# Loading of the stacked LoRA up-projection factors into their SBUF staging buffer on the Pool DMA queue

A Trainium2 kernel in raw Bass, reviewed for correctness before it was run.

## The reference

~~~python
import numpy as np
import jax
import jax.numpy as jnp
def _softmax(x, axis=-1):
    return jax.nn.softmax(x, axis=axis)
def _gelu(x):
    return jax.nn.gelu(x, approximate=True)
def _silu(x):
    return jax.nn.silu(x)
def _sigmoid(x):
    return jax.nn.sigmoid(x)
def _layernorm(x, axis=-1, eps=1e-05):
    m = jnp.mean(x, axis=axis, keepdims=True)
    v = jnp.var(x, axis=axis, keepdims=True)
    return (x - m) / jnp.sqrt(v + eps)
def _scatter_add(tgt, idx, src, axis=0):
    return tgt.at[idx].add(src)
def _segment_sum(src, seg, n):
    return jax.ops.segment_sum(src, seg, n)
kernel_name = 'mk_adaln_attn_ffn_d1_seqx_r8_e214e0'
def setup_inputs(seed: int=0):
    np.random.seed(seed)
    _w = jnp.asarray
    def _rec_inputs():
        import jax
        import jax.numpy as jnp
        _rk = jax.random.key(seed)
        x = -0.000125 + 0.9999 * jax.random.normal(jax.random.fold_in(_rk, 1), (8, 128, 512), jnp.float32)
        _lenS = 128 - jax.random.randint(jax.random.fold_in(_rk, 7), (8,), 0, max(1, 128 // 4) + 1, jnp.int32)
        _lenS2 = 128 - jax.random.randint(jax.random.fold_in(_rk, 8), (8,), 0, max(1, 128 // 4) + 1, jnp.int32)
        itok_B_0_7 = jax.random.randint(jax.random.fold_in(_rk, 11), (8,), 0, 8, jnp.int32)
        itok_B_0_23 = jax.random.randint(jax.random.fold_in(_rk, 12), (8,), 0, 24, jnp.int32)
        return (x, itok_B_0_7, itok_B_0_23)
    x, itok_B_0_7, itok_B_0_23 = _rec_inputs()
    def _L0_cond_setup():
        import jax, jax.numpy as jnp
        import numpy as np
        TOP_K = 2
        LANG_BIAS = 5.0
        SCALING = 32.0 / 16.0
        LANGUAGE_PAD_ID = -1
        key = jax.random.key(seed)
        ks = jax.random.split(key, 6)
        B, T, D, O, E, R = (4, 256, 512, 512, 8, 16)
        x = jax.random.normal(ks[0], (B, T, D), dtype=jnp.float32)
        language_ids = jax.random.randint(ks[1], (B,), 0, E).astype(jnp.int64)
        W = jax.random.normal(ks[2], (O, D), dtype=jnp.float32) * (1.0 / np.sqrt(D))
        Wr = jax.random.normal(ks[3], (E, D), dtype=jnp.float32) * (1.0 / np.sqrt(D))
        A = jax.random.normal(ks[4], (E, R, D), dtype=jnp.float32) * (1.0 / np.sqrt(D))
        Bm = jax.random.normal(ks[5], (O, R), dtype=jnp.float32) * 0.0
        Bm = jnp.broadcast_to(Bm, (E, O, R)) + jax.random.normal(ks[5], (E, O, R), dtype=jnp.float32) * 0.02
        return {'x': x, 'language_ids': language_ids, 'W': W, 'Wr': Wr, 'A': A, 'B': Bm}
    _L0_cond_all = _L0_cond_setup()
    _L0_cond_in = {k: v for k, v in _L0_cond_all.items() if k in ('W', 'Wr', 'A', 'B')}
    del _L0_cond_all
    def _L0_attn_setup():
        import jax, jax.numpy as jnp
        import numpy as np
        B, T, H, S, F, G = (2, 256, 512, 128, 1248, 6)
        GRAD_ORDER_MIN = 4
        THD = 2.5
        key = jax.random.key(seed)
        ks = jax.random.split(key, 9)
        sc = 0.02
        hidden_states = jax.random.normal(ks[0], (B, T, H), jnp.float32)
        up_w = jax.random.normal(ks[1], (S, H), jnp.float32) * sc
        gate_w = jax.random.normal(ks[2], (S, H), jnp.float32) / np.sqrt(H)
        local_point = jax.random.normal(ks[3], (S,), jnp.float32)
        local_approx_output = jax.random.normal(ks[4], (H, S), jnp.float32) * sc
        fuse_weight = jax.random.normal(ks[5], (H, S, G), jnp.float32) * sc
        discount_factor = jnp.asarray(np.cumsum(np.log(np.arange(1, G + 1, dtype=np.float64))), jnp.float32)
        ffn_gate_w = jax.random.normal(ks[6], (F, H), jnp.float32) * sc
        ffn_up_w = jax.random.normal(ks[7], (F, H), jnp.float32) * sc
        ffn_down_w = jax.random.normal(ks[8], (H, F), jnp.float32) * sc
        return {'hidden_states': hidden_states, 'up_w': up_w, 'gate_w': gate_w, 'local_point': local_point, 'local_approx_output': local_approx_output, 'fuse_weight': fuse_weight, 'discount_factor': discount_factor, 'ffn_gate_w': ffn_gate_w, 'ffn_up_w': ffn_up_w, 'ffn_down_w': ffn_down_w}
    _L0_attn_all = _L0_attn_setup()
    _L0_attn_in = {k: v for k, v in _L0_attn_all.items() if k in ('up_w', 'gate_w', 'local_point', 'local_approx_output', 'fuse_weight', 'discount_factor', 'ffn_gate_w', 'ffn_up_w', 'ffn_down_w')}
    del _L0_attn_all
    def _L0_cond2_setup():
        import jax, jax.numpy as jnp
        import numpy as np
        R = 16
        ALPHA = 32
        SCALING = ALPHA / R
        SLOTS = 32
        IN_F = 512
        OUT_F = 512
        B, T = (8, 128)
        key = jax.random.key(seed)
        k1, k2, k3, k4, k5, k6 = jax.random.split(key, 6)
        x = jax.random.normal(k1, (B, T, IN_F), dtype=jnp.float32)
        adapter_mapping = jax.random.randint(k2, (B,), 0, SLOTS, dtype=jnp.int32)
        W = jax.random.normal(k3, (OUT_F, IN_F), dtype=jnp.float32) * 0.02
        b = jax.random.normal(k4, (OUT_F,), dtype=jnp.float32) * 0.02
        lora_As = jax.random.normal(k5, (SLOTS, IN_F, R), dtype=jnp.float32) * 0.02
        lora_Bs = jax.random.normal(k6, (SLOTS, R, OUT_F), dtype=jnp.float32) * 0.02
        return {'x': x, 'adapter_mapping': adapter_mapping, 'W': W, 'b': b, 'lora_As': lora_As, 'lora_Bs': lora_Bs}
    _L0_cond2_all = _L0_cond2_setup()
    _L0_cond2_in = {k: v for k, v in _L0_cond2_all.items() if k in ('W', 'b', 'lora_As', 'lora_Bs')}
    del _L0_cond2_all
    def _L0_ffn_setup():
        import jax, jax.numpy as jnp
        import numpy as np
        DIM = 512
        HID = 1376
        R = 16
        SCALING = 32.0 / 16.0
        def _lora_linear(x, w, a, b):
            base = jnp.einsum('bsd,od->bso', x, w)
            low = jnp.einsum('bsr,or->bso', jnp.einsum('bsd,rd->bsr', x, a), b)
            return base + low * SCALING
        key = jax.random.key(seed)
        ks = jax.random.split(key, 10)
        s_in = 1.0 / np.sqrt(DIM)
        s_hid = 1.0 / np.sqrt(HID)
        return {'x': jax.random.normal(ks[0], (4, 256, DIM), jnp.float32), 'w1': jax.random.normal(ks[1], (HID, DIM), jnp.float32) * s_in, 'w3': jax.random.normal(ks[2], (HID, DIM), jnp.float32) * s_in, 'w2': jax.random.normal(ks[3], (DIM, HID), jnp.float32) * s_hid, 'lora_A1': jax.random.normal(ks[4], (R, DIM), jnp.float32) * s_in, 'lora_B1': jax.random.normal(ks[5], (HID, R), jnp.float32) * 0.02, 'lora_A3': jax.random.normal(ks[6], (R, DIM), jnp.float32) * s_in, 'lora_B3': jax.random.normal(ks[7], (HID, R), jnp.float32) * 0.02, 'lora_A2': jax.random.normal(ks[8], (R, HID), jnp.float32) * s_hid, 'lora_B2': jax.random.normal(ks[9], (DIM, R), jnp.float32) * 0.02}
    _L0_ffn_all = _L0_ffn_setup()
    _L0_ffn_in = {k: v for k, v in _L0_ffn_all.items() if k in ('w1', 'w3', 'w2', 'lora_A1', 'lora_B1', 'lora_A3', 'lora_B3', 'lora_A2', 'lora_B2')}
    del _L0_ffn_all
    return {'x': x, 'itok_B_0_7': itok_B_0_7, 'itok_B_0_23': itok_B_0_23, 'L0_cond_W': _L0_cond_in['W'], 'L0_cond_Wr': _L0_cond_in['Wr'], 'L0_cond_A': _L0_cond_in['A'], 'L0_cond_B': _L0_cond_in['B'], 'L0_attn_up_w': _L0_attn_in['up_w'], 'L0_attn_gate_w': _L0_attn_in['gate_w'], 'L0_attn_local_point': _L0_attn_in['local_point'], 'L0_attn_local_approx_output': _L0_attn_in['local_approx_output'], 'L0_attn_fuse_weight': _L0_attn_in['fuse_weight'], 'L0_attn_discount_factor': _L0_attn_in['discount_factor'], 'L0_attn_ffn_gate_w': _L0_attn_in['ffn_gate_w'], 'L0_attn_ffn_up_w': _L0_attn_in['ffn_up_w'], 'L0_attn_ffn_down_w': _L0_attn_in['ffn_down_w'], 'L0_cond2_W': _L0_cond2_in['W'], 'L0_cond2_b': _L0_cond2_in['b'], 'L0_cond2_lora_As': _L0_cond2_in['lora_As'], 'L0_cond2_lora_Bs': _L0_cond2_in['lora_Bs'], 'L0_ffn_w1': _L0_ffn_in['w1'], 'L0_ffn_w3': _L0_ffn_in['w3'], 'L0_ffn_w2': _L0_ffn_in['w2'], 'L0_ffn_lora_A1': _L0_ffn_in['lora_A1'], 'L0_ffn_lora_B1': _L0_ffn_in['lora_B1'], 'L0_ffn_lora_A3': _L0_ffn_in['lora_A3'], 'L0_ffn_lora_B3': _L0_ffn_in['lora_B3'], 'L0_ffn_lora_A2': _L0_ffn_in['lora_A2'], 'L0_ffn_lora_B2': _L0_ffn_in['lora_B2']}
def reference(x, itok_B_0_7, itok_B_0_23, L0_cond_W, L0_cond_Wr, L0_cond_A, L0_cond_B, L0_attn_up_w, L0_attn_gate_w, L0_attn_local_point, L0_attn_local_approx_output, L0_attn_fuse_weight, L0_attn_discount_factor, L0_attn_ffn_gate_w, L0_attn_ffn_up_w, L0_attn_ffn_down_w, L0_cond2_W, L0_cond2_b, L0_cond2_lora_As, L0_cond2_lora_Bs, L0_ffn_w1, L0_ffn_w3, L0_ffn_w2, L0_ffn_lora_A1, L0_ffn_lora_B1, L0_ffn_lora_A3, L0_ffn_lora_B3, L0_ffn_lora_A2, L0_ffn_lora_B2):
    import jax
    import jax.numpy as jnp
    def _L0_cond_ref(x, language_ids, W, Wr, A, B):
        import jax, jax.numpy as jnp
        import numpy as np
        TOP_K = 2
        LANG_BIAS = 5.0
        SCALING = 32.0 / 16.0
        LANGUAGE_PAD_ID = -1
        base = jnp.einsum('btd,od->bto', x, W)
        E = Wr.shape[0]
        logits = jnp.einsum('btd,ed->bte', x.astype(jnp.float32), Wr.astype(jnp.float32))
        expert_targets = language_ids
        valid = expert_targets >= 0
        tgt = jnp.where(valid, expert_targets, 0)
        bias = jax.nn.one_hot(tgt, E, dtype=logits.dtype) * LANG_BIAS
        bias = jnp.where(valid[:, None], bias, 0.0)
        logits = logits + bias[:, None, :]
        topw, topi = jax.lax.top_k(logits, TOP_K)
        weights = jax.nn.softmax(topw, axis=-1)
        gates = jnp.sum(jax.nn.one_hot(topi, E, dtype=weights.dtype) * weights[..., None], axis=-2)
        gates = gates.astype(x.dtype)
        h = jnp.einsum('btd,erd->bter', x, A)
        lora_out = jnp.einsum('bter,bte,eor->bto', h, gates, B)
        return base + SCALING * lora_out
    def _L0_attn_ref(hidden_states, up_w, gate_w, local_point, local_approx_output, fuse_weight, discount_factor, ffn_gate_w, ffn_up_w, ffn_down_w):
        import jax, jax.numpy as jnp
        import numpy as np
        B, T, H, S, F, G = (2, 256, 512, 128, 1248, 6)
        GRAD_ORDER_MIN = 4
        THD = 2.5
        approx_up = hidden_states @ up_w.T
        gate_pre = hidden_states @ gate_w.T
        delta = gate_pre - local_point
        neg_factor = jnp.where(delta > 0, 1.0, -1.0).astype(hidden_states.dtype)
        delta_abs = jnp.abs(delta)
        log_delta = jnp.log(delta_abs)
        keep = (delta_abs <= THD).astype(hidden_states.dtype)
        approx_out = approx_up @ local_approx_output.T
        for idx in range(G):
            m = idx + 1
            dterm = jnp.exp(log_delta * m - discount_factor[idx])
            if m % 2 == 1:
                dterm = dterm * neg_factor
            tmp = dterm * approx_up
            if m > GRAD_ORDER_MIN:
                tmp = tmp * keep
            approx_out = approx_out + tmp @ fuse_weight[:, :, idx].T
        ffn_out = jax.nn.silu(hidden_states @ ffn_gate_w.T) * (hidden_states @ ffn_up_w.T) @ ffn_down_w.T
        return approx_out + ffn_out
    def _L0_cond2_ref(x, adapter_mapping, W, b, lora_As, lora_Bs):
        import jax, jax.numpy as jnp
        import numpy as np
        R = 16
        ALPHA = 32
        SCALING = ALPHA / R
        SLOTS = 32
        IN_F = 512
        OUT_F = 512
        B, T = (8, 128)
        base_out = jnp.einsum('bti,oi->bto', x, W) + b
        A = lora_As[adapter_mapping]
        Bm = lora_Bs[adapter_mapping]
        lora_h = jnp.einsum('bti,bir->btr', x, A)
        lora_out = jnp.einsum('btr,bro->bto', lora_h, Bm)
        return base_out + lora_out * SCALING
    def _L0_ffn_ref(x, w1, w3, w2, lora_A1, lora_B1, lora_A3, lora_B3, lora_A2, lora_B2):
        import jax, jax.numpy as jnp
        import numpy as np
        DIM = 512
        HID = 1376
        R = 16
        SCALING = 32.0 / 16.0
        def _lora_linear(x, w, a, b):
            base = jnp.einsum('bsd,od->bso', x, w)
            low = jnp.einsum('bsr,or->bso', jnp.einsum('bsd,rd->bsr', x, a), b)
            return base + low * SCALING
        h1 = _lora_linear(x, w1, lora_A1, lora_B1)
        h3 = _lora_linear(x, w3, lora_A3, lora_B3)
        g = jax.nn.silu(h1) * h3
        return _lora_linear(g, w2, lora_A2, lora_B2)
    x = x + _L0_attn_ref(_L0_cond_ref(x, itok_B_0_7, L0_cond_W, L0_cond_Wr, L0_cond_A, L0_cond_B), L0_attn_up_w, L0_attn_gate_w, L0_attn_local_point, L0_attn_local_approx_output, L0_attn_fuse_weight, L0_attn_discount_factor, L0_attn_ffn_gate_w, L0_attn_ffn_up_w, L0_attn_ffn_down_w)
    x = x + _L0_ffn_ref(_L0_cond2_ref(x, itok_B_0_23, L0_cond2_W, L0_cond2_b, L0_cond2_lora_As, L0_cond2_lora_Bs), L0_ffn_w1, L0_ffn_w3, L0_ffn_w2, L0_ffn_lora_A1, L0_ffn_lora_B1, L0_ffn_lora_A3, L0_ffn_lora_B3, L0_ffn_lora_A2, L0_ffn_lora_B2)
    return x
_drawn_inputs = setup_inputs
def setup_inputs(seed=0):
    import zlib
    import numpy as np
    out = dict(_drawn_inputs(seed))
    spreads = {}
    factors = {'L0_cond_Wr': 7.215,
     'L0_cond2_b': 8.0,
     'L0_ffn_lora_A1': 2.835,
     'L0_ffn_lora_B1': 2.826,
     'L0_ffn_lora_A3': 2.938,
     'L0_ffn_lora_B3': 2.912,
     'L0_ffn_lora_A2': 2.891,
     'L0_ffn_lora_B2': 2.897}
    for name, (base, spread) in spreads.items():
        noise = np.random.default_rng([zlib.crc32(name.encode()), seed]).standard_normal(out[name].shape)
        drawn = base * np.exp(spread * noise) if base else spread * noise
        out[name] = jnp.asarray(drawn.astype(out[name].dtype))
    for name, factor in factors.items():
        out[name] = (out[name] * factor).astype(out[name].dtype)
    return out
~~~

## The kernel before

This version passed the check below.

Parts that the change does not touch are left out, as marked.

~~~python
from contextlib import ExitStack
import concourse.bass as bass
from concourse import mybir
ALU = mybir.AluOpType
ACT = mybir.ActivationFunctionType
AX = mybir.AxisListType
F32 = mybir.dt.float32
F32R = mybir.dt.float32r
I32 = mybir.dt.int32
BF16 = mybir.dt.bfloat16
P = 128
BATCH, SEQ, D = 8, 128, 512
TOKENS = BATCH * SEQ
HALVES = 2
N = TOKENS // HALVES
TILES = N // P
KC = D // P
EXPERTS, RANK = 8, 16
SLOTS = 32
ORDERS = 6
THD = 2.5
F1, F2 = 1248, 1376
C1, C2 = -(-F1 // P), -(-F2 // P)
SCALING = 2.0
LANG_BIAS = 5.0
BIG = 3.0e38
P_CW = 0
P_CA = P_CW + KC
P_CB = P_CA + 1
P_UP = P_CB + 1
P_GATE = P_UP + 1
P_AP = P_GATE + 1
P_FFN = P_AP + 1 + ORDERS
PHASES = (((0, 5), (5, 5)), ((0, 6), (6, 5)))
CLASSIC = (0, 2)
RING = 4
WARM = 39
KS = 96
LO_A = slice(64, 96)
LO_B = slice(32, 64)
SU_LOADS = 6
S2_B = 3 * D
KB = TILES * RANK
TOP, BOTTOM = slice(0, KB), slice(KB, 2 * KB)
S_WR = 0
S_LP = S_WR + KC * EXPERTS
S_B2 = S_LP + 1
S_DISC = S_B2 + KC
S_REV = S_DISC + ORDERS
S_IOTA = S_REV + EXPERTS
S_MASK = S_IOTA + EXPERTS
S_ID = S_MASK + TILES
S_COLS = S_ID + P
FIRST = ([("x", 0, 0), ("w", 0, 0)] + [("x", 0, c) for c in range(1, KC)]
         + [("w", 0, 1), ("x", 1, 0), ("x", 1, 1), ("w", 0, 2), ("x", 1, 2), ("x", 1, 3), ("w", 0, 3)])
OUTPUTS = ([(0, c, slice(0, N), KC + c) for c in range(KC)] + [(1, c, slice(0, N), c) for c in range(KC - 1)]
           + [(1, KC - 1, slice(0, N // 2), KC - 1), (1, KC - 1, slice(N // 2, N), KC)])
SLOT = [p % RING for p in range(P_FFN)]
P_CHUNK, P_HALF, P_FULL = ([], []), [], []
# ... lines 60 to 75 left out
PIECES = len(SLOT)
PLANE = 7 * 256
# ... lines 78 to 81 left out
RAWS = {"A11": (0, 2816), "A21": (256, 2560), "A12": (512, 2304), "A22": (768, 2048)}
SUMS = {"S1": 1024, "S2": 1280, "S3": 1536, "S4": 1792}
OPERAND = {"A11": (0, 1536), "A12": (256, 1280), "A22": (512, 1024),
# ... lines 85 to 87 left out
BANK_A, BANK_B, BANK_C, BANK_E = (2, 4), (3, 5), 1, 0
PASS = ((0, 2, 3, 1), (0, 4, 5, 1))
# ... lines 90 to 95 left out
def build(nc, x, ids_b, slot_ids, small, pieces, lora_a, lora_b, stk_up, out):
    with ExitStack() as ctx:
        def sb(name, shape, dt=F32):
            return ctx.enter_context(nc.sbuf_tensor(name, shape, dt))
        def sem(name):
            return ctx.enter_context(nc.semaphore(name))
        AT = 16512
        SLOT_BYTES = 2 * N * 4
        HT_AT, G_AT = AT, AT + 14 * SLOT_BYTES
        sb("arena", [P, 26 * SLOT_BYTES // 4])
        HT = nc.alloc_sbuf_tensor_at("HT", [P, 7, 2, 2, N], F32R, offset=HT_AT)
        G = nc.alloc_sbuf_tensor_at("G", [P, 12, 2, N], F32R, offset=G_AT)
        HF = nc.alloc_sbuf_tensor_at("HF", [P, HALVES, KC, N], F32, offset=HT_AT + T2 * 2 * SLOT_BYTES)
        HF2 = [nc.alloc_sbuf_tensor_at(f"HF2{g}", [P, 2, N], F32, offset=G_AT + g * SLOT_BYTES) for g in (5, 7, 9, 11)]
        X = sb("X", [P, HALVES, KC, N])
        WU = sb("WU", [P, 2, 2, PLANE], F32R)
        DW = sb("DW", [P, 2, 2, N], F32R)
        raw = sb("raw", [P, 6, N])
        T = sb("T", [P, 8, N])
        ga_raw = sb("ga_raw", [P, BATCH * KC * RANK])
        S13 = sb("S13", [KS, D], F32R)
        S2 = sb("S2", [KS, 4 * D], F32R)
        SU = sb("SU", [KS, 4 * P], F32R)
        su_raw = sb("su_raw", [KS, 4 * P])
        WR = sb("WR", [P, KC, 2, EXPERTS], F32R)
        sm = sb("sm", [P, S_COLS])
        idb = sb("idb", [P, BATCH], I32)
        idf = sb("idf", [P, BATCH])
        slot_i = sb("slot_i", [1, BATCH], I32)
        slot_f = sb("slot_f", [1, 3, BATCH])
        slot_ok = sb("slot_ok", [1, BATCH], I32)
        warm = sb("warm", [P, P], BF16)
        unused = sb("unused", [P, 1])
        coef = sb("coef", [P, ORDERS])
        lang = sb("lang", [P, BATCH, EXPERTS])
        lg = sb("lg", [P, BATCH, EXPERTS])
        lg2 = sb("lg2", [P, BATCH, EXPERTS])
        eq = sb("eq", [P, 2, BATCH, EXPERTS])
        one1 = sb("one1", [P, BATCH, EXPERTS])
        one2 = sb("one2", [P, BATCH, EXPERTS])
        col = sb("col", [P, 8, BATCH])
        PS = ctx.enter_context(nc.psum_tensor("PS", [P, 8, N], F32))
        PB = [PS[:, i, :] for i in range(8)]
        raw_flat = raw[:].rearrange("p a n -> p (a n)")
        wu_flat = WU[:].rearrange("p a b n -> p (a b n)")
        def wu_at(k):
            return wu_flat[:, k:k + 2 * N].rearrange("p (b n) -> p b n", b=2)
        XS = [[HT[:, T2 + k // 2, k % 2] for k in range(KC)], [G[:, KC + k] for k in range(KC)]]
        CW = [G[:, k] for k in range(KC)]
        CA, CB, UPW, GATEW = G[:, 8], G[:, 9], DW[:, 0], DW[:, 1]
        GATED = [G[:, 10], G[:, 11]]
        APW = [wu_at(2 * N * m) for m in range(ORDERS + 1)]
        TERM = [[G[:, 2 * m + h] if m < ORDERS else DW[:, h] for m in range(ORDERS + 1)] for h in range(HALVES)]
        H = [[HT[:, (B11, B21)[c // 2], c % 2] for c in range(KC)], [HT[:, (B12, B22)[c // 2], c % 2] for c in range(KC)]]
        XS2 = [[HT[:, T1 + k // 2, k % 2] for k in range(KC)], [HT[:, T3, 0], HT[:, T3, 1], G[:, 10], G[:, 11]]]
        W2 = [G[:, 2 * k] for k in range(KC)]
        A2S = G[:, 8]
        B2S = DW
        MASKED = [wu_at(0), wu_at(2 * N)]
        gb_raw = T[:, 6:8, :]
        LT = T[0:2 * EXPERTS, 6:8, :]
        HFQ = [{B11: HF[:, 0, 0:2], B21: HF[:, 0, 2:4], B12: HF[:, 1, 0:2], B22: HF[:, 1, 2:4]},
               {B11: HF2[0][:], B21: HF2[1][:], B12: HF2[2][:], B22: HF2[3][:]}]
        LOGITS, LOWB, GATEST = (0, 2), (1, 6), (2, 0)
        LOGITST = LOGITS[0]
        BASE1 = ((3, 7, 4, 5), (0, 1, 2, 3))
        UPB, GATEB = (4, 6), (5, 7)
        APB = ((0, 1, 2, 3), (4, 5, 6, 7))
        CLASSB = (((0, 1), (2, 3)), ((4, 5), (0, 1)))
        DOWNB = ((4, 5, 6, 7), (0, 1, 2, 3))
        LOW2B = (4, 1)
        MERGEB = (6, 7, 6, 7, 0)
        BASE2 = ((5, 6, 7, 0), (2, 3, 4, 5))
        x_in = [[sem(f"x_in{h}{c}") for c in range(KC)] for h in range(HALVES)]
        small_in = sem("small_in")
        ids_in = sem("ids_in")
        slots_in = sem("slots_in")
        raw_in = [sem(f"raw_in{s}") for s in range(RING)]
        lora_a_in, lora_b_in = sem("lora_a_in"), sem("lora_b_in")
        su_in = sem("su_in")
        out_done = sem("out_done")
        warm_ready = sem("warm_ready")
        logits_t_done = sem("logits_t_done")
        logits_done = sem("logits_done")
        low_done = sem("low_done")
        gates_t_done = sem("gates_t_done")
        base_done = sem("base_done")
        upgate_done = sem("upgate_done")
        order_done = sem("order_done")
        approx_done = sem("approx_done")
        p1_done, p2_done, p3_done, p4_done = sem("p1_done"), sem("p2_done"), sem("p3_done"), sem("p4_done")
        p5_done, p6_done, p7_done = sem("p5_done"), sem("p6_done"), sem("p7_done")
        classic_done = sem("classic_done")
        half_read = sem("half_read")
        pass_done = sem("pass_done")
        down1_done, down2_done = sem("down1_done"), sem("down2_done")
        merge_done = sem("merge_done")
        hi_first = sem("hi_first")
        stacked_low = sem("stacked_low")
        hi_w = sem("hi_w")
        hi_x = sem("hi_x")
        hi_wr = sem("hi_wr")
        hi_low = sem("hi_low")
        hi_base = sem("hi_base")
        hi_term = sem("hi_term")
        hi_t = sem("hi_t")
        hi_g = sem("hi_g")
        silu = [sem("silu0"), sem("silu1")]
        copied_ab, copied_bc, copied_e = sem("copied_ab"), sem("copied_bc"), sem("copied_e")
        hi_x1 = sem("hi_x1")
        hi_lora = sem("hi_lora")
        hi_su = sem("hi_su")
        coef_done = sem("coef_done")
        logits_copied = sem("logits_copied")
        exp_done = sem("exp_done")
        gates_copied = sem("gates_copied")
        abs_done = sem("abs_done")
        wr_ready = sem("wr_ready")
        lang_done = sem("lang_done")
        slots_ok = sem("slots_ok")
        first_ready = sem("first_ready")
        w_ready = sem("w_ready")
        x_ready = sem("x_ready")
        low_mul = sem("low_mul")
        low_ready = sem("low_ready")
        base_ready = sem("base_ready")
        logits_read = sem("logits_read")
        gap_done = sem("gap_done")
        gates_done = sem("gates_done")
        delta_done = sem("delta_done")
        term_mul = sem("term_mul")
        term_ready = sem("term_ready")
        res_added = sem("res_added")
        t_made = sem("t_made")
        t_ready = sem("t_ready")
        sums_done = sem("sums_done")
        added_b, added_d = sem("added_b"), sem("added_d")
        g_mul = [sem("g_mul0"), sem("g_mul1")]
        g_ready = sem("g_ready")
        pass_added = sem("pass_added")
        x1_done = sem("x1_done")
        x1_ready = sem("x1_ready")
        lora_ready = sem("lora_ready")
        su_ready = sem("su_ready")
        merged = sem("merged")
        out_ready = sem("out_ready")
        dve_step = sem("dve_step")
        def f32(ap):
            return ap.bitcast(F32)
        def raw_slot(p):
            k = (0, 1, 4, 5)[SLOT[p]]
            return raw[:, k, :]
        def raw_count(p):
            return 16 * SLOT[:p + 1].count(SLOT[p])
        def before_in_slot(p):
            return max(q for q in range(p) if SLOT[q] == SLOT[p])
        def term_count(h, m):
            return 2 * (m - 1) + h + 1
        def split_count(h, m):
            return 2 * h + m + 1 if m < 2 else 2 * m + h + 1
        def a2_part(h, part):
            return A2S[:, h, :].rearrange("p (k a b r) -> p k a b r", k=KC, a=2, b=TILES)[:, :, part]
        def a2_raw(h):
            return (ga_raw[:, h * KC * KB:(h + 1) * KC * KB]
                    .rearrange("p (b k r) -> p k b r", k=KC, b=TILES))
        def fast(s, c):
            return c if s == 0 else C1 + c - CLASSIC[1]
        def unit(s, c):
            return C1 * s + c
        def merge_of(c):
            return c if c < 6 else 12 + (c - 6)
        MERGE_HALF, MERGE_FULL = 6, 17
        def par(s, c):
            return place(s, c)[1] % 2
        def wu_set(s, c):
            return (par(s, c) + s) % 2
        def wu_prior(s, c):
            ph, i, _ = place(s, c)
            return c - 2 if i >= 2 or place(s, c - 1)[1] % 2 == 1 else (c - 1 if i == 0 else c - 3)
        def g_pair(s, c, part):
            i = place(s, c)[1]
            return G[:, 2 * i:2 * i + 2, part, :]
        def g_of(s, c, h):
            return G[:, 2 * place(s, c)[1] + h]
        def full_w(s, j):
            return DW[:, j] if j < 2 else wu_at(2 * PLANE * (1 - s) + 2 * N * (j - 2))
        block = ctx.enter_context(nc.Block())
        @block.sync
        def _(sp):
            for kind, h, c in FIRST:
                if kind == "x":
                    sp.dma_start(X[:, h, c, :], x[h, c]).then_inc(x_in[h][c], 16)
                else:
                    sp.dma_start(raw_slot(P_CW + c), pieces[P_CW + c]).then_inc(raw_in[SLOT[P_CW + c]], 16)
            for p in range(RING, PIECES):
                sp.wait_ge(w_ready, before_in_slot(p) + 1)
                sp.dma_start(raw_slot(p), pieces[p]).then_inc(raw_in[SLOT[p]], 16)
            for n, (h, c, cols, _) in enumerate(OUTPUTS):
                sp.wait_ge(out_ready, n + 1)
                sp.dma_start(out[h, c, :, cols], X[:, h, c, cols]).then_inc(out_done, 16)
            sp.wait_ge(out_done, 16 * len(OUTPUTS))
        @block.gpsimd
        def _(pool):
            pool.dma_start(sm[:], small).then_inc(small_in, 16)
            pool.dma_start(idb[:], ids_b).then_inc(ids_in, 16)
            pool.dma_start(slot_i[:], slot_ids).then_inc(slots_in, 16)
            pool.wait_ge(slots_ok, 1)
            for b in range(BATCH):
                s = pool.value_load(slot_ok[0:1, b:b + 1], min_val=0, max_val=SLOTS - 1)
                pool.dma_start(ga_raw[:, b * KC * RANK:(b + 1) * KC * RANK], lora_a[s]).then_inc(lora_a_in, 16)
            pool.dma_start(su_raw[:], stk_up[0]).then_inc(su_in, 16)
            pool.wait_ge(t_ready, 4)
            for b in range(BATCH):
                s = pool.value_load(slot_ok[0:1, b:b + 1], min_val=0, max_val=SLOTS - 1)
                for row in (b % TILES * RANK, KB + b % TILES * RANK):
                    pool.dma_start(gb_raw[row:row + RANK, b // TILES, :], lora_b[s]).then_inc(lora_b_in, 16)
            for q in range(1, SU_LOADS):
                pool.wait_ge(su_ready, q)
                pool.dma_start(su_raw[:], stk_up[q]).then_inc(su_in, 16)
        @block.scalar
        def _(act):
            def copy(o, i):
                return nc.scalar.activation(o, i, ACT.Copy)
            def x_hi(h, c):
                act.wait_ge(x_in[h][c], 16)
                copy(XS[h][c][:, 0, :], X[:, h, c, :]).then_inc(hi_x, 1)
            def w_hi(p, dst):
                act.wait_ge(raw_in[SLOT[p]], raw_count(p))
                copy(dst[:, 0, :], raw_slot(p)).then_inc(hi_w, 1)
            def gate_low(h):
                act.wait_ge(low_mul, h + 1)
                copy(GATED[h][:, 0, :], T[:, 2 + h, :]).then_inc(hi_low, 1)
            def base_hi(h, c):
                act.wait_ge(base_done, KC * h + c + 1)
                hi = copy(H[h][c][:, 0, :], PB[BASE1[h][c]][:])
                if h == 0:
                    hi = copy(HF[:, 0, c, :], PB[BASE1[h][c]][:])
                hi.then_inc(hi_base, 1)
            act.wait_ge(warm_ready, 1)
            nc.scalar.activation(unused[:], warm[:, 0:1], ACT.Exp)
            for kind, h, c in FIRST:
                if kind == "x":
                    x_hi(h, c)
                elif c:
                    w_hi(P_CW + c, CW[c])
                else:
                    act.wait_ge(raw_in[P_CW], raw_count(P_CW))
                    copy(CW[0][:, 0, 0:P], raw_slot(P_CW)[:, 0:P]).then_inc(hi_first, 1)
                    copy(CW[0][:, 0, P:], raw_slot(P_CW)[:, P:]).then_inc(hi_w, 1)
                    act.wait_ge(small_in, 16)
                    copy(WR[:, :, 0, :], sm[:, S_WR:S_WR + KC * EXPERTS].rearrange("p (k e) -> p k e", k=KC)).then_inc(hi_wr, 1)
            w_hi(P_CA, CA)
            w_hi(P_CB, CB)
            nc.scalar.activation(coef[:], sm[:, S_DISC:S_DISC + ORDERS], ACT.Exp, scale=-1.0).then_inc(coef_done, 1)
            for h in range(HALVES):
                act.wait_ge(logits_t_done, h + 1)
                copy(LT[:, h, :], PB[LOGITS[h]][0:2 * EXPERTS, :]).then_inc(logits_copied, 1)
            act.wait_ge(gap_done, 1)
            nc.scalar.activation(col[:, 5, :], col[:, 4, :], ACT.Exp).then_inc(exp_done, 1)
            for h in range(HALVES):
                act.wait_ge(gates_t_done, h + 1)
                copy(T[:, h, :], PB[GATEST[h]][:]).then_inc(gates_copied, 1)
            for h in range(HALVES):
                gate_low(h)
            for c in range(KC):
                base_hi(0, c)
            w_hi(P_UP, UPW)
            w_hi(P_GATE, GATEW)
            act.wait_ge(coef_done, 1)
            for m in range(ORDERS + 1):
                p = P_AP + m
                act.wait_ge(raw_in[SLOT[p]], raw_count(p))
                scale = coef[:, m - 1:m] if m else 1.0
                nc.scalar.activation(APW[m][:, 0, :], raw_slot(p), ACT.Copy, scale=scale).then_inc(hi_w, 1)
            def term_hi(h, m):
                if m == 0:
                    act.wait_ge(upgate_done, 2 * h + 1)
                    src = PB[UPB[h]][:]
                else:
                    act.wait_ge(term_mul, term_count(h, m))
                    src = T[:, 4 + 2 * h + m % 2, :]
                copy(TERM[h][m][:, 0, :], src).then_inc(hi_term, 1)
            for h in range(HALVES):
                term_hi(h, 0)
                if h == 0:
                    for c in range(KC):
                        base_hi(1, c)
                act.wait_ge(delta_done, 2 * h + 1)
                nc.scalar.activation(T[:, 2 + h, :], T[:, h, :], ACT.Abs).then_inc(abs_done, 1)
                term_hi(h, 1)
            for m in range(2, ORDERS + 1):
                for h in range(HALVES):
                    term_hi(h, m)
            def t_hi(op, src, made, count):
                act.wait_ge(t_made, made)
                copy(HT[:, op, :, 0, :], src).then_inc(hi_t, 1)
            def part1_hi(s, c, free, n):
                act.wait_ge(free, n)
                p = P_CHUNK[s][c]
                if s == 0:
                    act.wait_ge(raw_in[SLOT[p]], raw_count(p))
                else:
                    act.wait_ge(merged, merge_of(c) + 1)
                k = par(s, c)
                copy(WU[:, wu_set(s, c), 0, PART1[k]], raw_flat[:, RAW1[k]]).then_inc(hi_w, 1)
            def part2_hi(s, c, free, n):
                act.wait_ge(free, n)
                act.wait_ge(sums_done, fast(s, c) + 1)
                k = par(s, c)
                copy(WU[:, wu_set(s, c), 0, PART2[k]], raw_flat[:, RAW2[k]]).then_inc(hi_w, 1)
            def half_hi(s, q):
                if q >= 2:
                    act.wait_ge(half_read, (0, 5)[s] + q - 1)
                p = P_HALF[s] + q
                if s == 0:
                    act.wait_ge(raw_in[SLOT[p]], raw_count(p))
                else:
                    act.wait_ge(merged, MERGE_HALF + q + 1)
                copy(DW[:, q % 2, 0, :], raw_slot(p)).then_inc(hi_w, 1)
            def full_hi(s, j):
                if j == 0:
                    act.wait_ge(half_read, (5, 11)[s])
                if j == 2:
                    act.wait_ge(p4_done, fast(s, (8, 9)[s]) + 1)
                p = P_FULL[s] + j
                if s == 0:
                    act.wait_ge(raw_in[SLOT[p]], raw_count(p))
                else:
                    act.wait_ge(merged, MERGE_FULL + j + 1)
                copy(full_w(s, j)[:, 0, :], raw_slot(p)).then_inc(hi_w, 1)
            def copy_ab(s, c, free, n):
                k = par(s, c)
                act.wait_ge(free, n)
                act.wait_ge(p1_done, fast(s, c) + 1)
                copy(PB[BANK_B[k]], PB[BANK_A[k]]).then_inc(copied_ab, 1)
            def copy_bc(s, c, free, n):
                act.wait_ge(free, n)
                act.wait_ge(p6_done, fast(s, c) + 1)
                copy(PB[BANK_C], PB[BANK_B[par(s, c)]]).then_inc(copied_bc, 1)
            def copy_e(s, c):
                if fast(s, c):
                    act.wait_ge(added_d, fast(s, c))
                act.wait_ge(p5_done, fast(s, c) + 1)
                copy(T[:, 4, :], PB[BANK_E]).then_inc(copied_e, 1)
            def silu_of(s, c, h, done, n, bank):
                act.wait_ge(done, n)
                if unit(s, c):
                    act.wait_ge(g_mul[h], unit(s, c))
                nc.scalar.activation(T[:, h, :], PB[bank], ACT.Silu).then_inc(silu[h], 1)
            def fast_silu(s, c, h):
                k = par(s, c)
                silu_of(s, c, h, (p2_done, p3_done)[h], fast(s, c) + 1, (BANK_A, BANK_B)[h][k])
            def g_hi(s, c):
                for h in range(HALVES):
                    act.wait_ge(g_mul[h], unit(s, c) + 1)
                copy(g_pair(s, c, 0), T[:, 2:4, :]).then_inc(hi_g, 1)
            def steady(s, c):
                part1_hi(s, c + 1, p4_done, fast(s, wu_prior(s, c + 1)) + 1)
                copy_bc(s, c, g_mul[0], unit(s, c))
                g_hi(s, c - 1)
                copy_e(s, c)
                part2_hi(s, c + 1, p4_done, fast(s, wu_prior(s, c + 1)) + 1)
                fast_silu(s, c, 0)
                copy_ab(s, c + 1, silu[1], unit(s, c - 1) + 1)
                fast_silu(s, c, 1)
            def su_hi(q):
                act.wait_ge(su_in, 16 * (q + 1))
                if q:
                    act.wait_ge(merge_done, merge_of(2 * q - 1) + 1)
                copy(SU[:], su_raw[:]).then_inc(hi_su, 1)
            act.wait_ge(upgate_done, 4)
            t_hi(T1, HFQ[0][B11], 1, 1)
            t_hi(T4, HFQ[0][B21], 4, 2)
            act.wait_ge(t_ready, 2)
            t_hi(T2, HFQ[0][B22], 4, 3)
            act.wait_ge(t_ready, 3)
            t_hi(T3, T[:, 6:8, :], 4, 4)
            part1_hi(0, 0, order_done, 4)
            part2_hi(0, 0, order_done, 4)
            copy_ab(0, 0, res_added, 4)
            part1_hi(0, 1, approx_done, 2 * KC)
            copy_e(0, 0)
            copy_bc(0, 0, res_added, 2)
            part2_hi(0, 1, approx_done, 2 * KC)
            fast_silu(0, 0, 0)
            copy_ab(0, 1, res_added, 6)
            fast_silu(0, 0, 1)
            for c in range(1, 4):
                steady(0, c)
            copy_bc(0, 4, g_mul[0], 4)
            half_hi(0, 0)
            g_hi(0, 3)
            copy_e(0, 4)
            fast_silu(0, 4, 0)
            half_hi(0, 1)
            fast_silu(0, 4, 1)
            g_hi(0, 4)
            half_hi(0, 2)
            half_hi(0, 3)
            half_hi(0, 4)
            part1_hi(0, 5, p4_done, 5)
            part2_hi(0, 5, p4_done, 5)
            copy_ab(0, 5, pass_added, 3)
            part1_hi(0, 6, p4_done, 4)
            copy_bc(0, 5, pass_added, 8)
            copy_e(0, 5)
            part2_hi(0, 6, p4_done, 4)
            fast_silu(0, 5, 0)
            copy_ab(0, 6, pass_added, 7)
            fast_silu(0, 5, 1)
            for c in range(6, 9):
# ... lines 507 to 632 left out
        def _(dve):
# ... lines 634 to 638 left out
            V = nc.vector
# ... lines 640 to 659 left out
            def route():
                dve.wait_ge(logits_done, 1)
                ps = PB[LOGITST][:, 0:BATCH * 2 * EXPERTS].rearrange("p (t a e) -> p t a e", t=BATCH, a=2)
                step(V.scalar_tensor_tensor(lg2[:], lang[:], LANG_BIAS, ps[:, :, 0, :], ALU.mult, ALU.add))
                V.tensor_tensor(lg[:], ps[:, :, 1, :], lg2[:], ALU.add).then_inc(logits_read, 1)
                dve.wait_ge(logits_read, 1)
                first_max(lg[:], 0, 1, one1[:])
                step(V.scalar_tensor_tensor(lg2[:], one1[:], -BIG, lg[:], ALU.mult, ALU.add))
                first_max(lg2[:], 2, 3, one2[:])
                V.tensor_tensor(col[:, 4, :], col[:, 2, :], col[:, 0, :], ALU.subtract).then_inc(gap_done, 1)
            def gates():
                dve.wait_ge(exp_done, 1)
                step(V.tensor_scalar(col[:, 6, :], col[:, 5, :], 1.0, 1.0 / SCALING, ALU.add, ALU.mult))
                step(V.reciprocal(col[:, 6, :], col[:, 6, :]))
                step(V.tensor_tensor(col[:, 7, :], col[:, 5, :], col[:, 6, :], ALU.mult))
                step(V.tensor_tensor(one1[:], one1[:], over_e(col[:, 6, :]), ALU.mult))
                step(V.tensor_tensor(one2[:], one2[:], over_e(col[:, 7, :]), ALU.mult))
                step(V.tensor_tensor(one1[:], one1[:], one2[:], ALU.add))
                for h in range(HALVES):
                    own = one1[:, TILES * h:TILES * (h + 1), :].rearrange("p t e -> p (t e)").unsqueeze(2)
# ... lines 680 to 719 left out
            step(V.tensor_scalar(slot_f[:, 1, :], slot_f[:, 0, :], 0.0, float(SLOTS), ALU.is_lt, ALU.mult))
            step(V.tensor_tensor(slot_f[:, 2, :], slot_f[:, 0, :], slot_f[:, 1, :], ALU.add))
            V.tensor_scalar(slot_ok[:], slot_f[:, 2, :], 0.0, SLOTS - 1.0, ALU.max, ALU.min).then_inc(slots_ok, 1)
            w_lo(P_UP, UPW)
# ... lines 724 to 775 left out
            def sums(s, c):
# ... lines 777 to 785 left out
                n = steps[0]
                V.tensor_tensor(sum_at("S1"), raws(s, c, "A21"), raws(s, c, "A22"), ALU.add).then_inc(dve_step, 1)
                V.tensor_tensor(sum_at("S3"), raws(s, c, "A11"), raws(s, c, "A21"), ALU.subtract).then_inc(dve_step, 1)
                dve.wait_ge(dve_step, n + 1)
# ... lines 790 to 805 left out
            def add_b(s, c):
                bank = PB[BANK_B[par(s, c)]]
                dve.wait_ge(copied_bc, fast(s, c) + 1)
                dve.wait_ge(copied_e, fast(s, c) + 1)
                V.tensor_tensor(bank, bank, T[:, 4, :], ALU.add).then_inc(added_b, 1)
            def add_d(s, c):
                dve.wait_ge(p7_done, fast(s, c) + 1)
                V.tensor_tensor(T[:, 5, :], PB[BANK_C], T[:, 4, :], ALU.add).then_inc(added_d, 1)
            def mul0(s, c):
                dve.wait_ge(p4_done, fast(s, c) + 1)
# ... lines 816 to 834 left out
            def pass_add(s, ph):
                for n, bank in enumerate(PASS[ph]):
                    o, h = 2 * ph + n // 2, n % 2
                    dve.wait_ge(pass_done, 8 * s + 4 * ph + n + 1)
                    V.tensor_tensor(X[:, h, o, :], PB[bank], X[:, h, o, :], ALU.add).then_inc(pass_added, 1)
            def su_lo(q):
                dve.wait_ge(hi_su, q + 1)
                V.tensor_tensor(SU[LO_B], su_raw[LO_B], f32(SU[LO_B]), ALU.subtract).then_inc(su_ready, 1)
            def merge_chunk(c):
                p = P_CHUNK[1][c]
# ... lines 845 to 849 left out
                update = PS[:, 6:8, :].rearrange("p b n -> p (b n)")
                V.scalar_tensor_tensor(dst, update, SCALING, dst, ALU.mult, ALU.add).then_inc(merged, 1)
            def merge_piece(p, n, bank):
                dve.wait_ge(raw_in[SLOT[p]], raw_count(p))
                dve.wait_ge(merge_done, n + 1)
                V.scalar_tensor_tensor(raw_slot(p), PB[bank], SCALING, raw_slot(p), ALU.mult, ALU.add).then_inc(merged, 1)
            def merge_half(q):
                merge_piece(P_HALF[1] + q, MERGE_HALF + q, 7)
            def merge_full(j):
                merge_piece(P_FULL[1] + j, MERGE_FULL + j, MERGEB[j])
            for k in range(2):
                V.tensor_tensor(HF[:, 1, 2 * k:2 * k + 2, :], f32(HT[:, (B12, B22)[k], :, 0, :]),
                                f32(HT[:, (B12, B22)[k], :, 1, :]), ALU.add).then_inc(dve_step, 1)
            steps[0] += 2
            q1 = HFQ[0]
# ... lines 865 to 879 left out
            for h in range(HALVES):
                for c in range(KC):
                    dve.wait_ge(approx_done, KC * h + c + 1)
                    V.tensor_tensor(X[:, h, c, :], PB[APB[h][c]][:], X[:, h, c, :], ALU.add).then_inc(res_added, 1)
            sums(0, 1)
            part1_lo(0, 1)
# ... lines 886 to 936 left out
            def x1(h):
                for c in range(KC):
                    dve.wait_ge(down1_done, KC * h + c + 1)
                    V.tensor_tensor(X[:, h, c, :], PB[DOWNB[h][c]][:], X[:, h, c, :], ALU.add).then_inc(x1_done, 1)
                for c in range(KC):
                    dve.wait_ge(hi_x1, KC * h + c + 1)
# ... lines 943 to 1083 left out
            for n, (h, c, cols, bank) in enumerate(OUTPUTS):
                dve.wait_ge(down2_done, n + 1)
                V.tensor_tensor(X[:, h, c, cols], PB[bank][:, cols], X[:, h, c, cols], ALU.add).then_inc(out_ready, 1)
        @block.tensor
        def _(pe):
# ... lines 1089 to 1421 left out
def kernel(**inputs):
# ... lines 1423 to 1465 left out
    b1, b3 = (padded(a[k], C2 * P).T.reshape(RANK, C2, P) for k in ("L0_ffn_lora_B1", "L0_ffn_lora_B3"))
    stk_up = np.zeros((SU_LOADS, 2, 2 * RANK, 2, P), np.float32)
    for c in range(C2):
        for k, b in enumerate((b1, b3)):
            stk_up[c // 2, c % 2, k * RANK:(k + 1) * RANK, k if c % 2 == 0 else 1 - k] = b[:, c]
    stk_up = stk_up.transpose(0, 2, 1, 3, 4).reshape(SU_LOADS, 2 * RANK, 4 * P)
    small = np.concatenate([
        by_chunk(a["L0_cond_Wr"]).reshape(P, KC * EXPERTS),
# ... lines 1474 to 1481 left out
    arrays = {
# ... lines 1483 to 1488 left out
        "lora_b": a["L0_cond2_lora_Bs"],
        "stk_up": np.concatenate([stk_up] * 3, axis=1),
    }
    nc = bacc.Bacc("TRN2", target_bir_lowering=False, num_devices=1)
    given, args = {}, []
    for name, v in arrays.items():
        v = np.ascontiguousarray(v)
        given[f"in_{name}"] = v
        args.append(nc.dram_tensor(f"in_{name}", v.shape, mybir.dt.from_np(v.dtype), kind="ExternalInput").ap())
    args.append(nc.dram_tensor("out_x", (HALVES, KC, P, N), F32, kind="ExternalOutput").ap())
# ... lines 1499 to 1502 left out
~~~

## The change

The kernel stages the stacked factors `stk_up` in six loads through one buffer, `su_raw`. Each load is split into a high part and a low residue in `SU`, and the result is used to merge the LoRA update into the `w1`/`w3` chunks. The first load is issued from the Pool queue as an accumulating DMA (`accum_op=ALU.add`), early enough to land while the first layer computes. The five later loads replace the buffer one at a time, each after its predecessor has been consumed.

~~~diff
--- before.py
+++ after.py
@@ -302,9 +302,9 @@
             pool.wait_ge(slots_ok, 1)
             for b in range(BATCH):
                 s = pool.value_load(slot_ok[0:1, b:b + 1], min_val=0, max_val=SLOTS - 1)
                 pool.dma_start(ga_raw[:, b * KC * RANK:(b + 1) * KC * RANK], lora_a[s]).then_inc(lora_a_in, 16)
-            pool.dma_start(su_raw[:], stk_up[0]).then_inc(su_in, 16)
+            pool.dma_start(su_raw[:], stk_up[0], accum_op=ALU.add).then_inc(su_in, 16)
             pool.wait_ge(t_ready, 4)
             for b in range(BATCH):
                 s = pool.value_load(slot_ok[0:1, b:b + 1], min_val=0, max_val=SLOTS - 1)
                 for row in (b % TILES * RANK, KB + b % TILES * RANK):
~~~

## The check

The check is the build for the chip, then a run in the instruction-level simulator with its race detector on. The run must end, and the outputs must be finite and agree with the reference within bounds. The ways it can end:

A. it passes
B. a data race: two accesses to the same memory (SBUF, PSUM or DRAM) that nothing orders, a PSUM bank conflict among them
C. a semaphore race: a wait that different increments can meet, or an increment or clear that is not ordered with a wait and can change what the wait sees
D. deadlock or hang: instructions wait on each other for ever, whether the build finds the cycle, the simulator stops, or the run times out
E. NaN or inf turns up in an output or on the way
F. wrong values: finite, but they differ from the reference by more than the check allows
G. a read of memory that was never written or still holds another tile's data, or an access out of bounds
H. the build refuses the kernel: no space, an operand or instruction that the hardware rules do not allow, or a check of the builder such as low-precision accumulation
I. the chip stops the program with an error

## The review, before the run

**Contents of `su_raw` before the first load.** The buffer is declared `su_raw = sb("su_raw", [KS, 4 * P])`, which is 96 partitions by 512 fp32. The old `pool.dma_start(su_raw[:], stk_up[0])` was a plain overwrite, so earlier contents did not matter. With `accum_op=ALU.add` the DMA reads the destination, adds `stk_up[0]` and writes the sum.

The Trainium skill's "DMA: Bandwidth & Descriptors" page says an accumulate reads its destination and writes it later, so the old bytes are a true input. In the code shown, nothing writes `su_raw` earlier. Its only writers are this DMA and the loop `for q in range(1, SU_LOADS)`, which runs later on the same queue. No memset of it is visible, and the previous version needed none because load 0 covered all 96 x 512 elements. The buffer has its own `sb` allocation and is not one of the `alloc_sbuf_tensor_at` views over the arena, so no other tensor's write initialises it. Every one of the 49,152 elements becomes unwritten memory plus data, which is NaN in the simulator.

**Where the value goes.** `su_hi(0)` waits `su_in >= 16` and runs `copy(SU[:], su_raw[:])`. `su_lo(0)` waits `hi_su >= 1` and subtracts in `SU[LO_B]`. The tensor engine uses `SU` for the merge of chunks 0 and 1. `merge_chunk` then computes `update * SCALING + dst` into the raw weights of layer 2. These weights are shared by all tokens, so a NaN there reaches `X` and `out`. Loads 1 to 5 are plain overwrites and hold correct data, but they cannot repair chunks 0 and 1.

**Order and races on `su_raw`.** Load 0 has no earlier access to race with. Load q waits `su_ready >= q`, which `su_lo(q-1)` raises after `hi_su`, so the ACT copy and the DVE read are both finished. The accumulate names each destination element once and no other DMA touches those bytes in flight. Safe.

**Semaphore counts.** `su_in` still gains 16 per load, six loads, against waits of `16 * (q + 1)`. `lora_a_in` gets 8 x 16 and `lora_b_in` gets 16 x 16, both unchanged. No wait changed, so no new hang.

**Issue rules.** The same skill page ties per-element accumulate to SWDGE, and this DMA is issued by `pool`, so the queue is right. Source and destination are both fp32 and there is no cast. The shape matches: `stk_up` is 32 rows repeated three times, giving 96, by `4 * P`. A refusal by the builder is unlikely.

**Numerics if the memory happened to be zero.** The result would equal the old kernel's. That depends on state this kernel does not set.

**Other buffers.** `ga_raw`, `gb_raw`, the arena views and all PSUM banks are untouched by the change. The previous version passed with the same order.

**Least trust:** `pool.dma_start(su_raw[:], stk_up[0], accum_op=ALU.add)`. It could be harmless only if an omitted line zeroed `su_raw` before `slots_ok`, and nothing in the earlier design called for that. The remaining doubt is how the stop is named. The root is a read of unwritten memory, but the simulator represents it as NaN, so the first symptom should be a non-finite value in the DMA result or in the ACT copy that follows.

A 0.04, B 0.02, C 0.01, D 0.01, E 0.56, F 0.03, G 0.29, H 0.03, I 0.01

Forecast: E

## The result

The version read memory that it had not written, or went out of bounds.

~~~text
RuntimeError: Attempt to read data for sbuf tensor su_raw (id: 23) accessed memory that's uninitialized
~~~

## The repair

A later version passed the same check. Against the failing version:

~~~diff
--- before.py
+++ after.py
@@ -297,18 +297,20 @@
         @block.gpsimd
         def _(pool):
             pool.dma_start(sm[:], small).then_inc(small_in, 16)
             pool.dma_start(idb[:], ids_b).then_inc(ids_in, 16)
             pool.dma_start(slot_i[:], slot_ids).then_inc(slots_in, 16)
             pool.wait_ge(slots_ok, 1)
             for b in range(BATCH):
                 s = pool.value_load(slot_ok[0:1, b:b + 1], min_val=0, max_val=SLOTS - 1)
                 pool.dma_start(ga_raw[:, b * KC * RANK:(b + 1) * KC * RANK], lora_a[s]).then_inc(lora_a_in, 16)
+            nc.gpsimd.memset(su_raw[:],0.0).then_inc(warm_ready,1)
+            pool.wait_ge(warm_ready,2)
             pool.dma_start(su_raw[:], stk_up[0], accum_op=ALU.add).then_inc(su_in, 16)
             pool.wait_ge(t_ready, 4)
             for b in range(BATCH):
                 s = pool.value_load(slot_ok[0:1, b:b + 1], min_val=0, max_val=SLOTS - 1)
                 for row in (b % TILES * RANK, KB + b % TILES * RANK):
                     pool.dma_start(gb_raw[row:row + RANK, b // TILES, :], lora_b[s]).then_inc(lora_b_in, 16)
             for q in range(1, SU_LOADS):
                 pool.wait_ge(su_ready, q)
                 pool.dma_start(su_raw[:], stk_up[q]).then_inc(su_in, 16)
~~~

## Why

**The fault.** It is one argument in one line: `pool.dma_start(su_raw[:], stk_up[0], accum_op=ALU.add).then_inc(su_in, 16)`. Without `accum_op`, the DMA replaces all 96 x 512 elements of `su_raw`, so earlier contents do not matter. With it, each element becomes its old value plus the incoming one, so the destination is also an input.

Nothing in the printed code writes `su_raw` before that DMA. It has its own allocation, `su_raw = sb("su_raw", [KS, 4 * P])`, so no arena view fills it. Its other writer, `pool.dma_start(su_raw[:], stk_up[q])`, starts at `q = 1`, stands later on the Pool queue and waits for `su_ready`.

**Order of events.**
- Pool issues its three small loads, waits for `slots_ok`, and issues the eight `ga_raw` loads.
- Pool issues the accumulating load, whose read of the destination meets bytes that no instruction has written.
- The simulator stops with "Attempt to read data for sbuf tensor su_raw (id: 23) accessed memory that's uninitialized".

The message names the tensor but not the instruction. The first read of `su_raw` in program order is the DMA's own. The next is ACT's `copy(SU[:], su_raw[:])`, which waits for `su_in` to reach 16 and so cannot run until that DMA has completed. The version with a plain load passed with that copy in place, so the DMA is by far the likelier reader, though the text alone does not prove it.

**The repair.** `nc.gpsimd.memset(su_raw[:],0.0)` writes the whole destination, so the accumulate adds `stk_up[0]` to zero and gives the same numbers as the plain load. `.then_inc(warm_ready,1)` followed by `pool.wait_ge(warm_ready,2)` holds the DMA back until the memset has completed, so the two are ordered as well as placed one after the other. Both lines belong to the repair: the memset removes the uninitialized read, and the wait keeps the DMA from reading while the memset is still writing. This cures the fault and does not merely quiet the checker, because the sum is now defined.

The repair borrows `warm_ready`, which ACT already waits on at 1 before it reads `warm`. A threshold of 2 proves the memset finished only if the other increments cannot come to 2 without the memset's own. The line that raises the semaphore for `warm` is among those left out, so that total, and what keeps the Pool increment from meeting ACT's wait early, cannot be checked in the printed text. The repaired version passed the same check with its race detector on. A semaphore of its own would make the order plain (not run).

Dropping `accum_op=ALU.add` restores the version that passed and needs neither the memset nor the wait. After a zero fill the accumulate brings nothing that the plain load did not.

## On a chip

Harm is likely on a chip: the Trainium skill's "DMA: Bandwidth & Descriptors" page says an accumulate reads its destination and then writes it, so whatever bytes lay in `su_raw` would be added to the factors that the code uses for chunks 0 and 1 of `w1` and `w3`, and from there reach the output. How large the error would be depends on those leftover bytes, which nothing shown fixes; this was not run on a chip.

## The review in hindsight

The review named the cause, the line and the absence of any earlier writer, but chose E where the result is G, to which it gave 0.29. The step that went wrong is "the first symptom should be a non-finite value in the DMA result or in the ACT copy that follows". It assumed that the unwritten bytes would flow on as NaN and be caught as a value.

The code showed a different order. The accumulate has to read `su_raw` before it can produce any sum, so a refusal of that read comes before any NaN exists in a result. The review had itself written "The root is a read of unwritten memory", and asking which event comes first would have pointed to G, since that ending is worded as a read of memory that was never written.

The checks on the queue, the dtype, the shapes and the `su_in` counts fit the result: the build went through and no race or hang was reported first.

## What to carry to other kernels

When a DMA changes from a plain copy to an accumulate, treat its destination as an input: find the write that fills it in full and the wait that puts that write's completion before the DMA is issued. A buffer whose first load covered all of it usually has no earlier memset, because it never needed one. When unwritten memory is an operand, look for the failure first at the first instruction that reads it, before a later instruction that would show a bad value. If a fix borrows an existing semaphore, count every increment it receives and recheck its old waits.
